# A change to a kernel

A Trainium2 kernel in Tile for eight cores. Each change is traced through the code before it is run; then its result is given, and at the end why.

## The inputs

From the reference program:

~~~python
kernel_name = 'mk_decoder_preln_d1_seqx_r4_f9f6ab'
~~~

The reference program's inputs, by name, type and shape, before any split over the cores:

~~~text
x: bfloat16 [8, 256, 256]
ctx_1024: bfloat16 [8, 256, 256]
L0_attn_Wq: bfloat16 [256, 256]
L0_attn_bq: bfloat16 [256]
L0_attn_Wk: bfloat16 [256, 256]
L0_attn_bk: bfloat16 [256]
L0_attn_Wv: bfloat16 [256, 256]
L0_attn_bv: bfloat16 [256]
L0_attn_Wo: bfloat16 [256, 256]
L0_attn_bo: bfloat16 [256]
L0_xattn_Wq: bfloat16 [256, 256]
L0_xattn_Wk: bfloat16 [256, 256]
L0_xattn_Wv: bfloat16 [256, 256]
L0_xattn_Wfc: bfloat16 [256, 256]
L0_ffn_gamma: bfloat16 [256]
L0_ffn_beta: bfloat16 [256]
L0_ffn_Wg: bfloat16 [8, 256]
L0_ffn_W1: bfloat16 [8, 256, 1024]
L0_ffn_b1: bfloat16 [8, 1024]
L0_ffn_W2: bfloat16 [8, 1024, 256]
L0_ffn_b2: bfloat16 [8, 256]
~~~

## The kernel

This version passes the check below. Lines that stand in the diff are not repeated here, as marked.

~~~python
import numpy as np
import ml_dtypes
from concourse import bass, mybir
F32 = mybir.dt.float32
BF = mybir.dt.bfloat16
I32 = mybir.dt.int32
U32 = mybir.dt.uint32
AF = mybir.ActivationFunctionType
OP = mybir.AluOpType
AX = mybir.AxisListType
ET = mybir.EngineType
P = 128
EPS = 1e-5
W = 256
def input_shard_spec():
    ax = ("core_a", "core_b", "hbm")
    return {"x": (ax, None, None), "ctx_1024": (ax, None, None)}
def kernel(tc, ins, outs):
    nc = tc.nc
    with (
        tc.sbuf_pool(name="sb", bufs=1) as sb,
        tc.sbuf_pool(name="rot", bufs=4) as rot,
        tc.psum_pool(name="ps", bufs=6) as ps,
    ):
        body(tc, nc, ins, outs[0], sb, rot, ps)
def body(tc, nc, ins, out, sb, rot, ps):
    V, S, G, T, SY = nc.vector, nc.scalar, nc.gpsimd, nc.tensor, nc.sync
    g = lambda n: ins["L0_" + n]
    cb_ = np.zeros((P, 392), np.float32)
    cb_[:, 0:128] = np.eye(128)
    cb_[:, 128:256] = np.kron(np.eye(8), np.ones((16, 16)))
    cb_[:, 256:264] = np.kron(np.eye(8), np.ones((16, 1)))
    cb_[:, 264:392] = np.triu(np.ones((128, 128)), 1)
    cdram = nc.inline_tensor(cb_.astype(ml_dtypes.bfloat16), name="consts_bf")
    iodram = nc.inline_tensor(np.tile(np.arange(1, W + 1), (P, 1)).astype(ml_dtypes.bfloat16), name="consts_io")
    def bank(dt=F32, shape=None):
        return ps.tile(shape or [P, 512], dt, name="bank", tag="bank")
    def ld(eng, name, shape, src, dt=BF):
        t = sb.tile(shape, dt, name=name)
        eng.dma_start(out=t[:], in_=src)
        return t
    nat = lambda ap: ap.rearrange("(t p) d -> p t d", p=P)
    row = lambda ap: ap.rearrange("(o d) -> o d", o=1)
    S.preload_act_table_set("natural_log_exp_and_others")
    with tc.manual_schedule():
        xs = ld(SY, "xs", [P, 2, 256], nat(ins["x"][0, :, :]))
        cst = ld(S, "cst", [P, 392], cdram[:, :])
        ident, ltri = cst[:, 0:128], cst[:, 264:392]
        wk_n = ld(SY, "wk_n", [P, 2, 256], nat(g("attn_Wk")[:, :]))
        wq_n = ld(SY, "wq_n", [P, 2, 256], nat(g("attn_Wq")[:, :]))
        wv_n = ld(SY, "wv_n", [P, 2, 256], nat(g("attn_Wv")[:, :]))
        cx = ld(SY, "cx", [P, 2, 256], nat(ins["ctx_1024"][0, :, :]))
        wo_n = ld(SY, "wo_n", [P, 2, 256], nat(g("attn_Wo")[:, :]))
        wkv = sb.tile([P, 2, 2, 256], BF, name="wkv")
        SY.dma_start(out=wkv[:, :, 0, :], in_=nat(g("xattn_Wk")[:, :]))
        SY.dma_start(out=wkv[:, :, 1, :], in_=nat(g("xattn_Wv")[:, :]))
        qm = sb.tile([P, 2, 2, 256], BF, name="qm")
        SY.dma_start(out=qm[:, :, 0, :], in_=nat(g("xattn_Wq")[:, :]))
        wfc = sb.tile([P, 2, 264], BF, name="wfc")
        SY.dma_start(out=wfc[:, :, 0:256], in_=nat(g("xattn_Wfc")[:, :]))
        iota = ld(SY, "iota", [P, W], iodram[:, :])
        ones = sb.tile([P, 512], BF, name="ones")
        V.memset(ones[:, 0:256], 1.0)
        brow = sb.tile([P, 4, 256], BF, name="brow")
        V.memset(brow[:], 0.0)
        V.memset(ones[:, 256:512], 1.0)
        vin = sb.tile([P, 256], BF, name="vin")
# ... lines 68 to 82 stand in the diff
            SY.dma_start(out=w1[e][:], in_=g("ffn_W1")[e, :, :].rearrange("(k p) f -> p k f", p=P))
            SY.dma_start(out=w2[e][:], in_=g("ffn_W2")[e, :, :].rearrange("(k p) d -> p k d", p=P))
# ... lines 85 to 91 stand in the diff
            t = sb.tile([P, 1], F32, name=name)
            V.memset(t[:], float(val))
            return t[:]
        LN16 = float(0.5 * np.log(65536.0))
        c_eps, c_eps10, c_ln16, c_den = cb("c_eps", EPS), cb("c_eps10", 1e-10 / 1.00001), cb("c_ln16", LN16), cb("c_den", 1e-6)
        def warm(n):
            pw = bank()
            for _ in range(n):
                T.matmul(pw[:], ones[:, 0:P], ones[:], start=True, stop=True)
        def transp(src, ts=(0, 1), pt=None):
            pt = pt or bank(BF, [P, 2, 256])
            for t in ts:
                for k in range(2):
                    T.transpose(pt[:, k, t * P:(t + 1) * P], src[:, t, k * P:(k + 1) * P], ident)
            return pt
        def rsq(dst, src, bias, tag):
            l = rot.tile(list(src.shape), F32, name="l", tag="rsq" + tag)
            S.activation(l[:], src, AF.Ln, bias=bias)
# ... lines 110 to 119 stand in the diff
            V.bn_stats(st[:], xs[:, t, :])
            sts.append(st)
# ... lines 122 to 127 stand in the diff
        S.copy(wkT[:], pt[:])
        pt = transp(wq_n)
# ... lines 130 to 185 stand in the diff
        bet = cols[:, :, 9]
# ... lines 187 to 200 stand in the diff
            for j, r in ((0, vs), (1, None)):
                for t in range(2):
                    rhs = ones[:, 0:P] if r is None else r[:, t, m * P:(m + 1) * P]
                    T.matmul(pz[:, m, j, :], ks[:, t, m * P:(m + 1) * P], rhs, start=(t == 0), stop=(t == 1))
# ... lines 205 to 213 stand in the diff
            junk = rot.tile([P, 256], F32, name="junk")
            S.activation(junk[:], pc[t][:, 0:256], AF.Square, accum_out=nk[:, t:t + 1])
        vvs = []
        for t in range(2):
            vv = rot.tile([P, 256], F32, name="vv")
            S.copy(vv[:], pc[t][:, 256:512])
# ... lines 220 to 229 stand in the diff
        for m in range(2):
            pn = bank(F32, [P, 2, 256])
            for j in (1, 0):
                T.matmul(pn[:, j, :], kvm[:, m, j, :], qT[:, m, :], start=True, stop=True)
# ... lines 234 to 269 stand in the diff
            px = bank()
# ... lines 271 to 288 stand in the diff
        nq = sb.tile([P, 2], F32, name="nq")
        rn = sb.tile([P, 2], F32, name="rn")
        s2 = sb.tile([P, 2], F32, name="s2")
        lg = T2("lg", 8, F32)
        r0 = T2("r0", 8, F32)
        pos_ = []
        for t in range(2):
            po = bank()
            tt = slice(t * P, (t + 1) * P)
            for c in range(2):
                T.matmul(po[:], xT[:, c, tt], qm[:, c, :, :].rearrange("p a b -> p (a b)"), start=(c == 0), stop=(c == 1))
            pos_.append(po)
        for c in range(2):
            V.tensor_tensor(xsq[:, c, :], xT[:, c, :], xT[:, c, :], OP.mult)
# ... lines 303 to 308 stand in the diff
            for j in range(2):
                for k in range(2):
                    T.matmul(pr[:, t, 0:8], cT[:, k, tt], gT[:, j, k, :], start=(j + k == 0), stop=False)
            for j in range(2):
                for k in range(2):
# ... lines 314 to 360 stand in the diff
            V.max(mx[:, t, :], lg[:, t, :])
        for t in range(2):
            V.max_index(ix[:, t, :], mx[:, t, :], lg[:, t, :])
        io8b = io8[:].unsqueeze(1).to_broadcast([P, 2, 8])
# ... lines 365 to 386 stand in the diff
        def load_counts(key):
            eng, et = engs[key]
            k1, kw, k2 = eng.to_reg(1), eng.to_reg(W), eng.to_reg(2)
            _, cnt = nc.values_load_multi_w_load_instructions(ci[0:1, :], engines=[et], min_val=1, max_val=256, skip_runtime_bounds_check_because=WHY)
            for e in range(8):
                r1[key, e], r2[key, e] = eng.shape_register(e), eng.shape_register(8 + e)
            u = [(k1, k1)] * 3
            for e in range(0, 8, 2):
                eng.move_shape(
                    [r1[key, e], r2[key, e], r1[key, e + 1], r2[key, e + 1]],
                    [s for c in (cnt[e], cnt[e + 1]) for s in ([(k1, c)] + u, [(k1, c), (kw, k2)] + u[:2])],
                )
        def d1(ap, key, e):
            return ap.shape_from_register(r1[key, e])
        def d2(ap, key, e):
            return ap.shape_from_register(r2[key, e])
        ye = [T2(f"ye{i}", W) for i in range(2)]
        for y in ye:
            G.memset(y[:], 0.0)
        fsel = sb.tile([P, 8, W], BF, name="fsel")
        G.tensor_copy(fsel[:], ident[:, 0:8].unsqueeze(2).to_broadcast([P, 8, W]))
        acc = ps.tile([P, 2, 256], F32, name="acc", tag="acc", bufs=1)
        def onehot(e):
            pm_ = rot.tile([P, 2, W], BF, name="pm", bufs=3)
            for t in range(2):
                V.tensor_scalar(pm_[:, t, :], iota[:], pos[:, t, e:e + 1], None, OP.is_equal)
            return pm_
        def gather_mm(e, pm_):
            px = bank(F32, [P, 2, W])
            for k in range(2):
                for t in range(2):
                    T.matmul(d1(px[:, k, :], "pe", e), z[:, t, k * P:(k + 1) * P], d1(pm_[:, t, :], "pe", e), start=(t == 0), stop=(t == 1))
            return px
        def gather_ev(e, px):
            xg = rot.tile([P, 2, W], BF, name="xg", bufs=2)
# ... lines 422 to 440 stand in the diff
                ph = bank(F32, [P, 2, W])
                T.matmul(d2(ph[:], "pe", e), b1t[:, e, :], d2(fsel[:, 2 * b:2 * b + 2, :], "pe", e), start=True, stop=False, skip_group_check=True)
                for j in range(2):
                    f = 2 * b + j
                    for k in range(2):
                        T.matmul(d1(ph[:, j, :], "pe", e), w1[e][:, k, f * P:(f + 1) * P], d1(xg[:, k, :], "pe", e), start=False, stop=(k == 1), skip_group_check=True)
                S.activation(d2(hh[:, 2 * b:2 * b + 2, :], "act", e), d2(ph[:], "act", e), AF.Gelu_apprx_tanh)
            return hh
        def l2(e, hh):
            py = bank(F32, [P, 2, W])
            for d in range(2):
# ... lines 452 to 538 stand in the diff
    every = sb.tile([P, 8, 512], BF, name="every")
    with tc.collective(replica_groups=[list(range(8))], shared_outs=[every[:]], sems=1) as cc:
        (recv,) = cc.sems
        cc.remote_dma_broadcast_einops(every[:], fin[:].rearrange("p t d -> p (t d)"), remote_sem=recv, repeat="R p f -> S p R f")
        cc.wait_inc(recv, 16, acquire=[every[:]])
    for b in range(8):
        SY.dma_start(out=out[b, :, :].rearrange("(t p) d -> p t d", p=P), in_=every[:, b, :].rearrange("p (t d) -> p t d", t=2))
~~~

## The check

Each version is built for the chip and then run in the instruction-level simulator with its race detector on. The run must end, and the outputs must be finite and agree with the reference within bounds. A version can fail by a data race, a semaphore race, a deadlock, NaN or inf, wrong values, a read of memory that it has not written, or a refusal by the build. The simulator fills memory that was never written with NaN and refuses most reads of bytes that still belong to an earlier tile. Tile gives a tile its slot at its first write; tiles of one tag take their slots in the order in which the code first writes them, while other ready work may be reordered; a deadlock over slots is found when the kernel is built. The race detector takes semaphore waits and drains, with what follows from them, as order. Queue order serves between TensorE's matmuls and transposes, except in the row-tile case below; on another engine it does not order a compute instruction's write after an earlier compute instruction's read, whatever the distance. It also counts as data races, when nothing orders them, two engines on one PSUM bank and 32-partition quadrant, reads included; two matmuls from different row tiles of one tiling mode into one bank and quadrant; and two Pool instructions in which different Q7 cores both read or both write the same 16 partitions, the cores being counted from each operand's start partition. A wait on an engine's compute instruction covers its earlier compute instructions. Most reads of SBUF or PSUM bytes last written under another tensor's name are refused, padding included.

## Change 1, to the kernel above

~~~diff
--- before.py
+++ after.py
@@ -68,15 +68,19 @@
         V.memset(vin[:], 0.0)
         b2n = sb.tile([P, 256], BF, name="b2n")
         V.memset(b2n[:], 0.0)
-        for i, n in enumerate(["attn_bk", "attn_bq", "attn_bv", "attn_bo"]):
+        b1t = sb.tile([P, 8, P], BF, name="b1t")
+        def brow_ld(i, n):
             G.dma_start(out=brow[0:1, i, :], in_=row(g(n)[:]))
+        brow_ld(0, "attn_bk")
         G.dma_start(out=vin[0:8, :], in_=g("ffn_Wg")[:, :])
         G.dma_start(out=vin[8:9, :], in_=row(g("ffn_gamma")[:]))
         G.dma_start(out=vin[9:10, :], in_=row(g("ffn_beta")[:]))
-        b1t = sb.tile([P, 8, P], BF, name="b1t")
+        brow_ld(2, "attn_bv")
+        brow_ld(1, "attn_bq")
+        brow_ld(3, "attn_bo")
         V.memset(b1t[:], 0.0)
+        G.dma_start(out=b2n[0:8, :], in_=g("ffn_b2")[:, :])
         G.dma_start(out=b1t[0:8, :, :], in_=g("ffn_b1")[:, :].rearrange("e (k f) -> k e f", f=P))
-        G.dma_start(out=b2n[0:8, :], in_=g("ffn_b2")[:, :])
         w1 = [sb.tile([P, 2, 1024], BF, name=f"w1_{e}") for e in range(8)]
         w2 = [sb.tile([P, 8, 256], BF, name=f"w2_{e}") for e in range(8)]
         for e in range(8):
@@ -85,7 +89,6 @@
         onef = sb.tile([P, P], F32, name="onef")
         V.memset(onef[:], 1.0)
         boc = sb.tile([P, 256], BF, name="boc")
-        V.memset(boc[:], 0.0)
         gate = sb.tile([P, 2, P], BF, name="gate")
         V.memset(gate[:], 0.0)
         def cb(name, val):
@@ -110,10 +113,11 @@
             S.activation(dst, l[:], AF.Exp, scale=-0.5)
         def T2(name, w=256, dt=BF):
             return sb.tile([P, 2, w], dt, name=name)
-        warm(6)
+        warm(5)
         mv = sb.tile([P, 2, 2], F32, name="mv")
         rstd = sb.tile([P, 2], F32, name="rstd")
-        h, hT, xc = T2("h"), T2("hT"), T2("xc")
+        h, xc = T2("h"), T2("xc")
+        hT = sb.tile([P, 2, 2, P], BF, name="hT")
         sts = []
         for t in range(2):
             st = rot.tile([P, 6], F32, name="st")
@@ -122,6 +126,8 @@
         for t in range(2):
             V.bn_aggr(mv[:, t, :], sts[t][:])
         rsq(rstd[:], mv[:, :, 1], c_eps, "a")
+        for t in range(2):
+            V.tensor_scalar(xc[:, t, :], xs[:, t, :], mv[:, t, 0:1], None, OP.subtract)
         wkT, wqT, wvT, woT, wocT = T2("wkT"), T2("wqT"), T2("wvT"), T2("woT"), T2("wocT")
         wfT, wxqT, cT = T2("wfT"), T2("wxqT"), T2("cT")
         pt = transp(wk_n)
@@ -130,56 +136,18 @@
         S.copy(wqT[:], pt[:])
         for t in range(2):
             V.tensor_scalar(h[:, t, :], xs[:, t, :], mv[:, t, 0:1], rstd[:, t:t + 1], OP.subtract, OP.mult)
-        ph_ = bank(BF, [P, 2, 256])
-        for t in range(2):
-            transp(h, (t,), ph_)
-            V.tensor_copy(hT[:, :, t * P:(t + 1) * P], ph_[:, :, t * P:(t + 1) * P])
-        pt = transp(wv_n)
-        S.copy(wvT[:], pt[:])
-        pt = transp(cx)
-        S.copy(cT[:], pt[:])
-        ks, vs, qT = T2("ks"), T2("vs"), T2("qT")
-        pk = [bank() for _ in range(2)]
-        pq = bank(F32, [P, 2, 256])
-        o1 = ones[:, 0:P]
-        for j, wT in ((0, wkT), (1, wvT)):
-            for t in range(2):
-                dst = pk[t][:, j * 256:(j + 1) * 256]
-                T.matmul(dst, o1, brow[:, 2 * j, :], start=True, stop=False)
-                for k in range(2):
-                    T.matmul(dst, hT[:, k, t * P:(t + 1) * P], wT[:, k, :], start=False, stop=(k == 1))
-        for m in range(2):
-            T.matmul(pq[:, m, :], brow[:, 1, m * P:(m + 1) * P], ones[:, 0:256], start=True, stop=False)
-            for k in range(2):
-                T.matmul(pq[:, m, :], wqT[:, k, m * P:(m + 1) * P], hT[:, k, :], start=False, stop=(k == 1))
-        e_ = T2("phi_e", dt=F32)
-        m_ = T2("phi_m", dt=F32)
-        for t in range(2):
-            V.tensor_scalar(m_[:, t, :], pk[t][:, 0:256], 0.0, None, OP.min)
-            S.activation(e_[:, t, :], m_[:, t, :], AF.Exp)
-        for t in range(2):
-            S.copy(vs[:, t, :], pk[t][:, 256:512])
-        eq, rq = T2("eq", dt=F32), T2("rq", dt=F32)
-        S.activation(rq[:], pq[:], AF.Relu, scale=-1.0)
-        S.activation(eq[:], rq[:], AF.Exp, scale=-1.0)
-        for t in range(2):
-            V.scalar_tensor_tensor(ks[:, t, :], pk[t][:, 0:256], 1.0, e_[:, t, :], OP.add, OP.max)
-        pto = transp(wo_n)
+        for t in range(2):
+            ph_ = bank(BF, [P, 2, P])
+            for k in range(2):
+                T.transpose(ph_[:, k, :], h[:, t, k * P:(k + 1) * P], ident)
+            V.tensor_copy(hT[:, t, :, :], ph_[:])
         small = ps.tile([P, 256], F32, name="small", tag="small", bufs=1)
         for k in range(2):
-            for c in range(2):
-                T.matmul(small[:, k:k + 1], wo_n[:, c, k * P:(k + 1) * P], ones[:, 0:1], start=(c == 0), stop=(c == 1))
-        for k in range(2):
             T.matmul(small[:, 16 + k * 10:26 + k * 10], vin[:, k * P:(k + 1) * P], ident[:, 0:10], start=True, stop=True)
-        pc = [bank() for _ in range(2)]
-        for t in range(2):
-            for k in range(2):
-                T.matmul(pc[t][:], cT[:, k, t * P:(t + 1) * P], wkv[:, k, :, :].rearrange("p a b -> p (a b)"), start=(k == 0), stop=(k == 1))
+        ptv = transp(wv_n)
         cols = sb.tile([P, 2, 10], F32, name="cols")
         V.tensor_copy(cols[:], small[:, 16:36].rearrange("p (k e) -> p k e", k=2))
-        wom = sb.tile([P, 2], F32, name="wom")
-        V.tensor_scalar(wom[:], small[:, 0:2], 1.0 / 256, None, OP.mult)
-        V.tensor_copy(woT[:], pto[:])
+        V.tensor_copy(wvT[:], ptv[:])
         gam = sb.tile([P, 2], F32, name="gam")
         gb = sb.tile([P, 2, 16], F32, name="gb")
         G.tensor_scalar(gam[:], cols[:, :, 8], float(1.00001 ** -0.5), None, OP.mult)
@@ -187,14 +155,59 @@
         for k in range(2):
             G.tensor_scalar(gb[:, k, 0:8], cols[:, k, 0:8], gam[:, k:k + 1], None, OP.mult)
             G.tensor_scalar(gb[:, k, 8:16], cols[:, k, 0:8], cols[:, k, 9:10], None, OP.mult)
-        for t in range(2):
-            G.tensor_scalar(xc[:, t, :], xs[:, t, :], mv[:, t, 0:1], None, OP.subtract)
-        bom = sb.tile([1, 8], F32, name="bom")
-        V.bn_stats(bom[:, 0:6], brow[0:1, 3, :])
-        V.bn_aggr(bom[:, 6:8], bom[:, 0:6])
-        V.tensor_scalar(boc[0:1, :], brow[0:1, 3, :], bom[:, 6:7], None, OP.subtract)
-        io8 = sb.tile([P, 8], F32, name="io8")
-        V.tensor_scalar(io8[:], iota[:, 0:8], -1.0, None, OP.add)
+        ks, vs, qT = T2("ks"), T2("vs"), T2("qT")
+        o1 = ones[:, 0:P]
+        pk = []
+        for t in range(2):
+            pk.append(bank())
+            for k in range(2):
+                T.matmul(pk[t][:, 0:256], hT[:, t, k, :], wkT[:, k, :], start=(k == 0), stop=False)
+            T.matmul(pk[t][:, 0:256], o1, brow[:, 0, :], start=False, stop=True)
+        ptc = transp(cx)
+        S.copy(cT[:], ptc[:])
+        pv = bank(F32, [P, 2, 256])
+        for t in range(2):
+            for k in range(2):
+                T.matmul(pv[:, t, :], hT[:, t, k, :], wvT[:, k, :], start=(k == 0), stop=False)
+            T.matmul(pv[:, t, :], o1, brow[:, 2, :], start=False, stop=True)
+        pq = bank(F32, [P, 2, 256])
+        for m in range(2):
+            for k in range(2):
+                T.matmul(pq[:, m, :], wqT[:, k, m * P:(m + 1) * P], hT[:, :, k, :], start=(k == 0), stop=False)
+            T.matmul(pq[:, m, :], brow[:, 1, m * P:(m + 1) * P], ones[:, 0:256], start=False, stop=True)
+        e_ = T2("phi_e", dt=F32)
+        m_ = T2("phi_m", dt=F32)
+        for t in range(2):
+            V.tensor_scalar(m_[:, t, :], pk[t][:, 0:256], 0.0, None, OP.min)
+            S.activation(e_[:, t, :], m_[:, t, :], AF.Exp)
+        eq, rq = T2("eq", dt=F32), T2("rq", dt=F32)
+        S.copy(vs[:], pv[:])
+        S.activation(rq[:], pq[:], AF.Relu, scale=-1.0)
+        S.activation(eq[:], rq[:], AF.Exp, scale=-1.0)
+        for t in range(2):
+            V.scalar_tensor_tensor(ks[:, t, :], pk[t][:, 0:256], 1.0, e_[:, t, :], OP.add, OP.max)
+        pto = transp(wo_n)
+        for k in range(2):
+            for c in range(2):
+                T.matmul(small[:, k:k + 1], wo_n[:, c, k * P:(k + 1) * P], ones[:, 0:1], start=(c == 0), stop=(c == 1))
+        pc = [bank() for _ in range(2)]
+        for t in range(2):
+            for k in range(2):
+                T.matmul(pc[t][:], cT[:, k, t * P:(t + 1) * P], wkv[:, k, :, :].rearrange("p a b -> p (a b)"), start=(k == 0), stop=(k == 1))
+        wom = sb.tile([P, 2], F32, name="wom")
+        V.tensor_copy(woT[:], pto[:])
+        V.tensor_scalar(wom[:], small[:, 0:2], 1.0 / 256, None, OP.mult)
+        bom = sb.tile([1, 1], F32, name="bom")
+        junkb = sb.tile([1, 256], F32, name="junkb")
+        V.scalar_tensor_tensor(junkb[:], brow[0:1, 3, :], 1.0 / 256, ones[0:1, 0:256], OP.mult, OP.mult, accum_out=bom[:])
+        for k in range(2):
+            G.tensor_scalar(wocT[:, k, :], woT[:, k, :], wom[:, k:k + 1], None, OP.subtract)
+        G.tensor_scalar(boc[0:1, :], brow[0:1, 3, :], bom[:], None, OP.subtract)
+        for k in range(2):
+            T.matmul(small[:, 48:64], onef[:], gb[:, k, :], start=(k == 0), stop=(k == 1))
+        gsb = sb.tile([P, 16], F32, name="gsb")
+        V.tensor_copy(gsb[:], small[:, 48:64])
+        cbias = gsb[:, 8:16]
         kvm = sb.tile([P, 2, 2, P], BF, name="kvm")
         pz = bank(F32, [P, 2, 2, P])
         for m in range(2):
@@ -205,9 +218,6 @@
         mask = cst[:, 128:256].unsqueeze(1).to_broadcast([P, 2, P])
         for m in range(2):
             V.tensor_tensor(kvm[:, m, :, :], pz[:, m, :, :], mask, OP.mult)
-        for k in range(2):
-            T.matmul(small[:, 48:64], onef[:], gb[:, k, :], start=(k == 0), stop=(k == 1))
-        ptf = transp(wfc[:, :, 0:256])
         nk = sb.tile([P, 2], F32, name="nk")
         rk = sb.tile([P, 2], BF, name="rk")
         for t in range(2):
@@ -220,10 +230,10 @@
             vvs.append(vv)
         for m in range(2):
             V.scalar_tensor_tensor(qT[:, m, :], pq[:, m, :], 1.0, eq[:, m, :], OP.add, OP.max)
-        gsb = sb.tile([P, 16], F32, name="gsb")
-        V.tensor_copy(gsb[:], small[:, 48:64])
-        cbias = gsb[:, 8:16]
         V.tensor_scalar(nk[:], nk[:], 1e-24, None, OP.max)
+        S.activation(nk[:], nk[:], AF.Ln, scale=65536.0)
+        S.activation(rk[:], nk[:], AF.Exp, scale=-0.5, bias=c_ln16)
+        ptf = transp(wfc[:, :, 0:256])
         oT = T2("oT")
         ld_, rd = T2("ld_", dt=F32), T2("rd", dt=F32)
         pns = []
@@ -234,36 +244,38 @@
             pns.append(pn)
         for m in range(2):
             S.activation(ld_[:, m, :], pns[m][:, 1, :], AF.Ln, bias=c_den)
+        for m in range(2):
             S.activation(rd[:, m, :], ld_[:, m, :], AF.Exp, scale=-1.0)
-        S.activation(nk[:], nk[:], AF.Ln, scale=65536.0)
-        S.activation(rk[:], nk[:], AF.Exp, scale=-0.5, bias=c_ln16)
-        for k in range(2):
-            G.tensor_scalar(wocT[:, k, :], woT[:, k, :], wom[:, k:k + 1], None, OP.subtract)
+        prod = T2("prod")
+        for t in range(2):
+            V.tensor_tensor(prod[:, t, :], pc[t][:, 0:256], vvs[t][:], OP.mult)
+        for m in range(2):
+            for t in range(2):
+                T.matmul(small[:, 96 + m:97 + m], prod[:, t, m * P:(m + 1) * P], rk[:, t:t + 1], start=(t == 0), stop=(t == 1))
+        ptx = transp(qm[:, :, 0, :])
         gcen = sb.tile([P, 2, 8], F32, name="gcen")
         gT = sb.tile([P, 2, 2, 8], BF, name="gT")
-        V.tensor_copy(wfT[:], ptf[:])
         for k in range(2):
             V.scalar_tensor_tensor(gcen[:, k, :], gsb[:, 0:8], -1.0 / 256, gb[:, k, 0:8], OP.mult, OP.add)
+        V.tensor_copy(wfT[:], ptf[:])
         V.tensor_copy(gT[:, 0, :, :], gcen[:])
+        kvc = sb.tile([P, 2], F32, name="kvc")
+        V.tensor_copy(kvc[:], small[:, 96:98])
         V.tensor_tensor(gT[:, 1, :, :], gcen[:], gT[:, 0, :, :], OP.subtract)
-        prod = T2("prod")
-        for t in range(2):
-            V.tensor_tensor(prod[:, t, :], pc[t][:, 0:256], vvs[t][:], OP.mult)
-        for m in range(2):
-            V.tensor_tensor(oT[:, m, :], pns[m][:, 0, :], rd[:, m, :], OP.mult)
-        for m in range(2):
-            for t in range(2):
-                T.matmul(small[:, 96 + m:97 + m], prod[:, t, m * P:(m + 1) * P], rk[:, t:t + 1], start=(t == 0), stop=(t == 1))
+        for m in range(2):
+            V.tensor_scalar(wxqT[:, m, :], ptx[:, m, :], kvc[:, m:m + 1], None, OP.mult)
         for m in range(2):
             for j in range(2):
                 for k in range(2):
                     T.matmul(small[:, 64 + m * 8:72 + m * 8], wfT[:, k, m * P:(m + 1) * P], gT[:, j, k, :], start=(j + k == 0), stop=(j + k == 2))
-        ptx = transp(qm[:, :, 0, :])
-        kvc = sb.tile([P, 2], F32, name="kvc")
-        V.tensor_copy(kvc[:], small[:, 96:98])
+        for m in range(2):
+            V.tensor_tensor(oT[:, m, :], pns[m][:, 0, :], rd[:, m, :], OP.mult)
         V.tensor_copy(wfc[:, :, 256:264], small[:, 64:80].rearrange("p (m e) -> p m e", m=2))
-        V.tensor_scalar(wxqT[:, 0, :], ptx[:, 0, :], kvc[:, 0:1], None, OP.mult)
-        S.mul(wxqT[:, 1, :], ptx[:, 1, :], kvc[:, 1:2])
+        pa = ps.tile([P, 2, 256], F32, name="pa", tag="acc", bufs=1)
+        for t in range(2):
+            T.matmul(pa[:, t, :], ident, xs[:, t, :], start=(t == 0), stop=False, skip_group_check=True)
+            T.matmul(pa[:, t, :], ident, cx[:, t, :], start=False, stop=False, skip_group_check=True)
+            T.matmul(pa[:, t, :], o1, brow[:, 3, :], start=False, stop=False, skip_group_check=True)
         xT, xsq = T2("x1cT"), T2("xsq")
         pxs = []
         for c in range(2):
@@ -271,18 +283,26 @@
             for t in range(2):
                 T.matmul(px[:, t * P:(t + 1) * P], xc[:, t, c * P:(c + 1) * P], ident, start=(t == 0), stop=False, skip_group_check=True)
             T.matmul(px[:, 0:256], boc[:, c * P:(c + 1) * P], ones[:, 0:256], start=False, stop=False, skip_group_check=True)
-            for m in range(2):
-                T.matmul(px[:, 0:256], wocT[:, m, c * P:(c + 1) * P], oT[:, m, :], start=False, stop=(m == 1), skip_group_check=True)
             pxs.append(px)
+        for m in range(2):
+            for c in range(2):
+                T.matmul(pxs[c][:, 0:256], wocT[:, m, c * P:(c + 1) * P], oT[:, m, :], start=False, stop=(m == 1), skip_group_check=True)
         V.tensor_copy(xT[:, 0, :], pxs[0][:, 0:256])
         S.copy(xT[:, 1, :], pxs[1][:, 0:256])
         mg = sb.tile([P, 2, 8], BF, name="mg")
+        pms = []
         for c in range(2):
-            pm = bank()
+            pm_ = bank()
             for m in range(2):
-                T.matmul(pm[:, 0:264], wxqT[:, m, c * P:(c + 1) * P], wfc[:, m, :], start=(m == 0), stop=(m == 1))
-            S.copy(qm[:, c, 1, :], pm[:, 0:256])
-            V.tensor_copy(mg[:, c, :], pm[:, 256:264])
+                T.matmul(pm_[:, 0:264], wxqT[:, m, c * P:(c + 1) * P], wfc[:, m, :], start=(m == 0), stop=(m == 1))
+            pms.append(pm_)
+        S.copy(qm[:, 0, 1, :], pms[0][:, 0:256])
+        V.tensor_copy(qm[:, 1, 1, :], pms[1][:, 0:256])
+        for c in range(2):
+            V.tensor_copy(mg[:, c, :], pms[c][:, 256:264])
+        for t in range(2):
+            for m in range(2):
+                T.matmul(pa[:, t, :], oT[:, m, t * P:(t + 1) * P], woT[:, m, :], start=False, stop=(m == 1), skip_group_check=True)
         x2 = T2("x2", dt=F32)
         z = T2("z")
         mv2 = sb.tile([P, 2, 2], F32, name="mv2")
@@ -303,6 +323,15 @@
         for t in range(2):
             for c in range(2):
                 T.matmul(small[:, 104 + t:105 + t], xsq[:, c, t * P:(t + 1) * P], ones[:, 0:1], start=(c == 0), stop=(c == 1))
+        y1 = T2("y1", dt=F32)
+        ve1 = sb.tile([P, 2], F32, name="ve1")
+        iv1 = sb.tile([P, 2], F32, name="iv1")
+        lb1 = sb.tile([P, 2], F32, name="lb1")
+        V.tensor_copy(y1[:], pa[:])
+        V.tensor_scalar(ve1[:], small[:, 104:106], 1.0 / 256, EPS, OP.mult, OP.add)
+        V.reciprocal(iv1[:], ve1[:])
+        S.activation(lb1[:], ve1[:], AF.Ln)
+        V.tensor_scalar(lb1[:], lb1[:], -0.5, LN16, OP.mult, OP.add)
         pr = small[:, 112:144].rearrange("p (t e) -> p t e", t=2)
         for t in range(2):
             tt = slice(t * P, (t + 1) * P)
@@ -314,47 +343,31 @@
                     T.matmul(pr[:, t, 0:8], xT[:, k, tt], gT[:, j, k, :], start=False, stop=(j + k == 2))
             for k in range(2):
                 T.matmul(pr[:, t, 8:16], xT[:, k, tt], mg[:, k, :], start=(k == 0), stop=(k == 1))
-        pa = ps.tile([P, 2, 256], F32, name="pa", tag="acc", bufs=1)
-        for t in range(2):
-            T.matmul(pa[:, t, :], ident, xs[:, t, :], start=(t == 0), stop=False, skip_group_check=True)
-            T.matmul(pa[:, t, :], ident, cx[:, t, :], start=False, stop=False, skip_group_check=True)
-            T.matmul(pa[:, t, :], o1, brow[:, 3, :], start=False, stop=False, skip_group_check=True)
-            for m in range(2):
-                T.matmul(pa[:, t, :], oT[:, m, t * P:(t + 1) * P], woT[:, m, :], start=False, stop=(m == 1), skip_group_check=True)
         for t in range(2):
             junk = rot.tile([P, 256], F32, name="junk")
             S.activation(junk[:], pos_[t][:, 0:256], AF.Square, accum_out=nq[:, t:t + 1])
-        y1 = T2("y1", dt=F32)
-        ve1 = sb.tile([P, 2], F32, name="ve1")
-        iv1 = sb.tile([P, 2], F32, name="iv1")
-        lb1 = sb.tile([P, 2], F32, name="lb1")
-        V.tensor_scalar(ve1[:], small[:, 104:106], 1.0 / 256, EPS, OP.mult, OP.add)
-        V.reciprocal(iv1[:], ve1[:])
-        S.activation(lb1[:], ve1[:], AF.Ln)
+        for t in range(2):
+            V.tensor_scalar(nq[:, t:t + 1], nq[:, t:t + 1], iv1[:, t:t + 1], 1e-24, OP.mult, OP.max)
+            S.activation(rn[:, t:t + 1], nq[:, t:t + 1], AF.Ln, scale=65536.0)
+            S.activation(rn[:, t:t + 1], rn[:, t:t + 1], AF.Exp, scale=-0.5, bias=lb1[:, t:t + 1])
         V.tensor_copy(r0[:], pr[:, :, 0:8])
-        V.tensor_copy(y1[:], pa[:])
-        V.tensor_scalar(lb1[:], lb1[:], -0.5, LN16, OP.mult, OP.add)
-        V.tensor_tensor(nq[:], nq[:], iv1[:], OP.mult)
-        V.tensor_scalar(nq[:], nq[:], 1e-24, None, OP.max)
-        S.activation(rn[:], nq[:], AF.Ln, scale=65536.0)
-        for t in range(2):
-            S.activation(rn[:, t:t + 1], rn[:, t:t + 1], AF.Exp, scale=-0.5, bias=lb1[:, t:t + 1])
         sts = []
         for t in range(2):
             V.scalar_tensor_tensor(x2[:, t, :], pos_[t][:, 256:512], rn[:, t:t + 1], y1[:, t, :], OP.mult, OP.add)
+        for t in range(2):
             st = rot.tile([P, 6], F32, name="st")
             V.bn_stats(st[:], x2[:, t, :])
             sts.append(st)
-        warm(8)
+        warm(6)
         for t in range(2):
             V.bn_aggr(mv2[:, t, :], sts[t][:])
         rsq(s2[:], mv2[:, :, 1], c_eps10, "b")
-        s3 = sb.tile([P, 2], F32, name="s3")
-        rsq(s3[:], mv2[:, :, 1], c_eps, "c")
         for t in range(2):
             V.scalar_tensor_tensor(r0[:, t, :], pr[:, t, 8:16], rn[:, t:t + 1], r0[:, t, :], OP.mult, OP.add)
         mx = T2("mx", 8, F32)
         ix = T2("ix", 8, U32)
+        io8 = sb.tile([P, 8], F32, name="io8")
+        V.tensor_scalar(io8[:], iota[:, 0:8], -1.0, None, OP.add)
         for t in range(2):
             V.scalar_tensor_tensor(lg[:, t, :], r0[:, t, :], s2[:, t:t + 1], cbias, OP.mult, OP.add)
         for t in range(2):
@@ -365,22 +378,25 @@
         oh = sb.tile([P, 2, 2, 8], F32, name="oh")
         for j in range(2):
             V.tensor_tensor(oh[:, j, :, :], io8b, ix[:, :, j:j + 1].to_broadcast([P, 2, 8]), OP.is_equal)
-        sel = T2("sel", 8)
-        V.tensor_tensor(sel[:], oh[:, 0, :, :], oh[:, 1, :, :], OP.add)
-        pp = small[:, 160:192]
+        cs = T2("cs", 24)
+        sel = cs[:, :, 16:24]
+        V.tensor_tensor(sel, oh[:, 0, :, :], oh[:, 1, :, :], OP.add)
+        pp = small[:, 160:208]
         T.matmul(pp[:, 0:8], ltri, sel[:, 0, :], start=True, stop=True)
         T.matmul(pp[:, 8:16], ltri, sel[:, 1, :], start=True, stop=False)
         T.matmul(pp[:, 8:16], ones[:, 0:P], sel[:, 0, :], start=False, stop=True)
         for t in range(2):
             T.matmul(pp[:, 16:24], ones[:, 0:P], sel[:, t, :], start=(t == 0), stop=(t == 1))
+        s3 = sb.tile([P, 2], F32, name="s3")
         nm = sb.tile([P, 2], F32, name="nm")
         V.tensor_scalar(nm[:], mx[:, :, 0], -1.0, None, OP.mult)
         for t in range(2):
             V.tensor_scalar(z[:, t, :], x2[:, t, :], mv2[:, t, 0:1], s2[:, t:t + 1], OP.subtract, OP.mult)
         pos = T2("pos", 8, F32)
-        V.scalar_tensor_tensor(pos[:], pp[:, 0:16].rearrange("p (t e) -> p t e", t=2), 1.0, sel[:], OP.add, OP.mult)
-        ci = sb.tile([1, 8], I32, name="ci")
-        V.tensor_scalar(ci[0:1, :], pp[0:1, 16:24], 1.0, None, OP.max)
+        V.scalar_tensor_tensor(pos[:], pp[:, 0:16].rearrange("p (t e) -> p t e", t=2), 1.0, sel, OP.add, OP.mult)
+        ci = sb.tile([1, 16], I32, name="ci")
+        V.tensor_scalar(ci[0:1, 0:8], pp[0:1, 16:24], 1.0, None, OP.max)
+        rsq(s3[:], mv2[:, :, 1], c_eps, "c")
         WHY = "sums of 0/1 selections of this core's 256 tokens"
         engs = {"pe": (T, ET.PE), "act": (S, ET.Activation), "dve": (V, ET.DVE)}
         r1, r2 = {}, {}
@@ -422,19 +438,6 @@
             for k in range(2):
                 V.tensor_scalar(d1(xg[:, k, :], "dve", e), d1(px[:, k, :], "dve", e), gam[:, k:k + 1], bet[:, k:k + 1], OP.mult, OP.add)
             return xg
-        def scat_w(e):
-            pw = rot.tile([P, 2, W], BF, name="pw", bufs=2)
-            for t in range(2):
-                V.tensor_scalar(pw[:, t, :], iota[:], pos[:, t, e:e + 1], gatef[:, t, e:e + 1], OP.is_equal, OP.mult)
-            return pw
-        def scat_t(e, pw):
-            pt = bank(BF, [P, 2, 2, P])
-            for j in range(2):
-                for t in range(2):
-                    T.transpose(pt[:, j, t, :], pw[:, t, j * P:(j + 1) * P], ident)
-            gs_ = rot.tile([P, 2, 2, P], BF, name="gs_", bufs=3)
-            S.copy(gs_[:], pt[:])
-            return gs_
         def l1(e, xg):
             hh = rot.tile([P, 8, W], BF, name="hh", bufs=2)
             for b in range(4):
@@ -452,87 +455,123 @@
                 for f in range(8):
                     T.matmul(d1(py[:, d, :], "pe", e), w2[e][:, f, d * P:(d + 1) * P], d1(hh[:, f, :], "pe", e), start=(f == 0), stop=(f == 7))
             V.tensor_copy(d2(ye[e % 2][:], "dve", e), d2(py[:], "dve", e))
-        def back_t(e):
-            pt = bank(BF, [P, 2, 256])
-            for j in range(2):
-                for d in range(2):
-                    T.transpose(pt[:, j, d * P:(d + 1) * P], ye[e % 2][:, d, j * P:(j + 1) * P], ident)
-            return pt
-        def back_ev(pt):
-            ys = rot.tile([P, 2, 256], BF, name="ys", bufs=2)
-            V.tensor_copy(ys[:], pt[:])
-            return ys
-        def back_mm(e, ys, gs_):
-            for t in range(2):
-                for j in range(2):
-                    T.matmul(acc[:, t, :], gs_[:, j, t, :], ys[:, j, :], start=False, stop=(e == 7 and j == 1), skip_group_check=True)
-        pm = [None] * 8
-        pw = [None] * 8
-        pm[0] = onehot(0)
+        yT = sb.tile([P, 2, 512 + W], BF, name="yT")
+        ys = sb.tile([P, 4, 256], BF, name="ys")
+        GT = sb.tile([P, 4, 2, P], BF, name="GT")
         ex = T2("ex", 8, F32)
         ssum = sb.tile([P, 2], F32, name="ssum")
         dn = sb.tile([P, 2], F32, name="dn")
         gt = sb.tile([P, 2, 2], F32, name="gt")
         gatef = T2("gatef", 8, F32)
+        gT2 = sb.tile([P, 2, P], BF, name="gT2")
+        posc = sb.tile([P, 2, 2, 2], F32, name="posc")
+        pw = [T2(f"pw{i}", W) for i in range(2)]
+        res = T2("res", dt=F32)
+        a3 = sb.tile([P, 2], F32, name="a3")
+        c3 = sb.tile([P, 2], F32, name="c3")
+        def gates_a():
+            V.scalar_tensor_tensor(dn[:], ssum[:], 1e-9, ex[:, :, 1], OP.mult, OP.add)
+            V.tensor_tensor_scan(cs[:, 0, 1:9], ones[:, 0:8], cs[:, 0, 16:24], 0.0, OP.mult, OP.add)
+            V.tensor_scalar(dn[:], dn[:], 1.0, None, OP.add)
+            V.tensor_tensor_scan(cs[:, 1, 1:9], ones[:, 0:8], cs[:, 1, 16:24], 0.0, OP.mult, OP.add)
+            V.reciprocal(gt[:, 0, :], dn[:])
+            for t in range(2):
+                T.matmul(pp[:, 24:32], ones[:, 0:P], cs[:, t, 0:8], start=(t == 0), stop=(t == 1))
+            V.tensor_tensor(gt[:, 1, :], gt[:, 0, :], ex[:, :, 1], OP.mult)
+            for t in range(2):
+                V.tensor_scalar(gatef[:, t, :], oh[:, 0, t, :], gt[:, 0, t:t + 1], None, OP.mult)
+            for t in range(2):
+                V.scalar_tensor_tensor(gate[:, t, 0:8], oh[:, 1, t, :], gt[:, 1, t:t + 1], gatef[:, t, :], OP.mult, OP.add)
+            V.tensor_copy(ci[0:1, 8:16], pp[0:1, 24:32])
+        def gates_b():
+            offs = sb.tile([P, 8], F32, name="offs")
+            V.tensor_copy(offs[:], pp[:, 24:32])
+            pq2 = T2("pq2", 8, F32)
+            pr2 = sb.tile([P, 2, 2, 8], F32, name="pr2")
+            V.tensor_tensor(pq2[:], pos[:], offs[:].unsqueeze(1).to_broadcast([P, 2, 8]), OP.add)
+            for j in range(2):
+                V.tensor_tensor(pr2[:, j, :, :], pq2[:], oh[:, j, :, :], OP.mult)
+            V.tensor_reduce(posc[:, 0, :, :], pr2[:], AX.X, OP.add)
+            V.tensor_scalar(posc[:, 1, :, :], posc[:, 0, :, :], -256.0, None, OP.add)
+        def scat(i):
+            for t in range(2):
+                tmp = rot.tile([P, 2, W], BF, name="ptmp", bufs=2)
+                for j in range(2):
+                    V.tensor_scalar(tmp[:, j, :], iota[:], posc[:, i, j, t:t + 1], gt[:, j, t:t + 1], OP.is_equal, OP.mult)
+                G.tensor_tensor(pw[i][:, t, :], tmp[:, 0, :], tmp[:, 1, :], OP.add)
+        def scat_t(i):
+            pt = bank(BF, [P, 2, 2, P])
+            for j in range(2):
+                for t in range(2):
+                    T.transpose(pt[:, j, t, :], pw[i][:, t, j * P:(j + 1) * P], ident)
+            S.copy(GT[:, 2 * i:2 * i + 2, :, :], pt[:])
+        def place(e):
+            V.tensor_copy(yT[:, :, bass.ds(off[e], W)], ye[e % 2][:])
+        def back(i):
+            pt = bank(BF, [P, 2, 256])
+            for j in range(2):
+                for d in range(2):
+                    T.transpose(pt[:, j, d * P:(d + 1) * P], yT[:, d, (2 * i + j) * P:(2 * i + j + 1) * P], ident)
+            V.tensor_copy(ys[:, 2 * i:2 * i + 2, :], pt[:])
+            return pt
+        def back_mm(i):
+            for t in range(2):
+                for j in range(2 * i, 2 * i + 2):
+                    T.matmul(acc[:, t, :], GT[:, j, t, :], ys[:, j, :], start=False, stop=(j == 3), skip_group_check=True)
+        pm = [None] * 8
+        pm[0] = onehot(0)
+        V.memset(cs[:, :, 0:1], 0.0)
         for t in range(2):
             S.activation(ex[:, t, :], mx[:, t, :], AF.Exp, bias=nm[:, t:t + 1], accum_out=ssum[:, t:t + 1])
+        S.preload_act_table_set("gelu_apprx_tanh_and_others")
         load_counts("pe")
         px = gather_mm(0, pm[0])
         load_counts("dve")
+        load_counts("act")
         xg = gather_ev(0, px)
-        load_counts("act")
         pm[1] = onehot(1)
         px = gather_mm(1, pm[1])
         xgn = gather_ev(1, px)
-        V.scalar_tensor_tensor(dn[:], ssum[:], 1e-9, ex[:, :, 1], OP.mult, OP.add)
-        V.tensor_scalar(dn[:], dn[:], 1.0, None, OP.add)
-        V.reciprocal(gt[:, 0, :], dn[:])
-        V.tensor_tensor(gt[:, 1, :], gt[:, 0, :], ex[:, :, 1], OP.mult)
-        for t in range(2):
-            V.tensor_scalar(gatef[:, t, :], oh[:, 0, t, :], gt[:, 0, t:t + 1], None, OP.mult)
-            V.scalar_tensor_tensor(gatef[:, t, :], oh[:, 1, t, :], gt[:, 1, t:t + 1], gatef[:, t, :], OP.mult, OP.add)
-        pw[0] = scat_w(0)
-        V.tensor_copy(gate[:, :, 0:8], gatef[:])
-        pm[2] = onehot(2)
-        res = T2("res", dt=F32)
-        a3 = sb.tile([P, 2], F32, name="a3")
-        c3 = sb.tile([P, 2], F32, name="c3")
-        gT2 = sb.tile([P, 2, P], BF, name="gT2")
-        gs_ = [None] * 8
-        ysl = [None] * 8
         for e in range(8):
             if 1 <= e < 7:
                 px = gather_mm(e + 1, pm[e + 1])
-            if e > 0:
-                pt = back_t(e - 1)
             hh = l1(e, xg)
             if e > 0:
                 if e < 7:
                     xgn = gather_ev(e + 1, px)
-                ysl[e - 1] = back_ev(pt)
-            else:
+                place(e - 1)
+            if e == 0:
+                gates_a()
+                pm[2] = onehot(2)
+                _, off = nc.values_load_multi_w_load_instructions(ci[0:1, 8:16], engines=[ET.DVE], min_val=0, max_val=512, skip_runtime_bounds_check_because=WHY)
+            elif e < 6:
+                pm[e + 2] = onehot(e + 2)
+            if e == 1:
+                gates_b()
                 for t in range(2):
                     T.matmul(small[:, t * P:(t + 1) * P], gate[:, t, :], ident, start=True, stop=True)
                 V.tensor_copy(gT2[:], small[:].rearrange("p (t c) -> p t c", t=2))
                 V.tensor_scalar(a3[:], s3[:], 1.0, None, OP.add)
                 V.tensor_tensor(c3[:], s3[:], mv2[:, :, 0], OP.mult)
+            if e == 2:
+                for t in range(2):
+                    T.matmul(acc[:, t, :], gT2[:, t, :], b2n[:], start=(t == 0), stop=False, skip_group_check=True)
+            if e in (2, 3):
+                scat(e - 2)
+            if e == 3:
                 for t in range(2):
                     G.tensor_scalar(res[:, t, :], x2[:, t, :], a3[:, t:t + 1], c3[:, t:t + 1], OP.mult, OP.subtract)
-            gs_[e] = scat_t(e, pw[e])
-            if e == 0:
-                for t in range(2):
-                    T.matmul(acc[:, t, :], gT2[:, t, :], b2n[:], start=(t == 0), stop=False, skip_group_check=True)
-            else:
-                back_mm(e - 1, ysl[e - 1], gs_[e - 1])
-            if e < 7:
-                pw[e + 1] = scat_w(e + 1)
-            if 2 <= e + 2 < 8 and pm[e + 2] is None:
-                pm[e + 2] = onehot(e + 2)
+            if e in (4, 5):
+                scat_t(e - 4)
+            if e == 7:
+                back(0)
             l2(e, hh)
+            if e == 7:
+                back_mm(0)
             xg = xgn
-        pt = back_t(7)
-        ysl[7] = back_ev(pt)
-        back_mm(7, ysl[7], gs_[7])
+        place(7)
+        back(1)
+        back_mm(1)
         fin = T2("fin")
         for t in range(2):
             V.tensor_tensor(fin[:, t, :], acc[:, t, :], res[:, t, :], OP.add)
~~~

### Trace

1. Hunks in order.
   - @@68: bias loads reordered on the Pool queue; `b1t` is declared earlier; `b2n` loads before `b1t`.
   - @@85: `V.memset(boc[:], 0.0)` is removed.
   - @@110–130: `warm(5)`; `hT` becomes `[P, 2, 2, P]`, indexed (t, k); `xc` moves to VectorE; one bank per `ph_`; `wvT` moves to VectorE; `small[:, 16:36]` is written earlier.
   - @@187: K, V, Q projections are rewritten with banks `pk`, `pv`, `pq`; `bom` becomes `[1, 1]` by `accum_out`; `wocT` and the row-0 write of `boc` go to Pool.
   - @@205–271: normalisation reordered; `pa` (tag acc) opens early; `wxqT` on VectorE; the `boc` matmul stays.
   - @@303–360: `y1`, `ve1`, `lb1`, `rn` reordered; `warm(6)`.
   - @@365: `cs` `[P, 2, 24]` holds `sel` at 16:24; `pp` widens to 160:208; `ci` grows to 16.
   - @@422–538: per-expert scatter is replaced by `yT` (768 columns), `off`, `place`, `scat`, `back`.

2. @@68. Does `b1t` get its memset before the load? `V.memset(b1t[:], 0.0)` stands before `G.dma_start(out=b1t[0:8, ...])`. `b2n`, `vin` and `brow` keep their memsets, and each tile's writers are tracked. Closed.

3. @@85 with @@187 and @@271. Who writes `boc` now? The old code had `V.memset(boc[:], 0.0)` over 128 partitions, then a VectorE write of row 0. The new code has one writer: `G.tensor_scalar(boc[0:1, :], brow[0:1, 3, :], bom[:], None, OP.subtract)`, which is partition 0, 256 columns. The reader is unchanged: `T.matmul(px[:, 0:256], boc[:, c * P:(c + 1) * P], ones[:, 0:256], ...)`, whose stationary operand is `[128, 128]`.
   - At c=0 it takes partitions 0..127, columns 0..127; at c=1, columns 128..255. In both, partitions 1..127 have no writer.
   - Does another line fill them? The lines left out of the listing there stand in the diff; those of 85 to 91 include `onef`, `gate` and `boc`, and only the first two keep a memset. No added line has `memset(boc`.
   - Could the read be harmless? The moving operand `ones[:, 0:256]` is 1.0 on all partitions, by `V.memset(ones[:, 0:256], 1.0)`. The Trainium skill states that a matmul computes `lhsT.T @ rhs`, so all 128 contraction rows enter the sum. The 127 unwritten rows, NaN here, would therefore, if the read is let through, reach every element of `px[:, 0:256]`, then `xT`, the logits and the output.
   - Ordering cannot help: there is no write to order. This is a read of bytes never written, on every schedule and every core.

4. `hT`. For t=0, k=0, the transpose of `h[:, 0, 0:128]` lands in `ph_[:, 0, :]`, then `hT[:, 0, :, :]`. `pk` uses `hT[:, t, k, :]` as `[128, 128]` stationary. `pq` takes `hT[:, :, k, :]`, 2 runs of 128, against an output of 256 columns: counts agree, token order is t-major. Whether the builder takes a `[P, 2, 128]` operand against a `[P, 256]` output is not settled by a printed line, so no verdict rests on it.

5. Bias matmuls now come last in `pk`, `pv`, `pq`. With k=0 `start=True`, k=1 and bias without, each group is finished before the next start in its bank, so the bits cleared by the next start cost no open sum. `pv` t=1 starts only after t=0 stopped. Closed.

6. `small`. New writers: `pp[:, 24:32]` is columns 184:192, t=0 start, t=1 add, consecutive in the code. The groups at 0:2, 48:64, 64:80, 96:98 and 104:106 are each consecutive too. At e=1 the gate transposes overwrite all 256 columns; `ci[0:1, 8:16]` in `gates_a` and `offs` in `gates_b` are copied earlier, and Tile serialises two engines on one bank within a tensor. Closed by `V.tensor_copy(offs[:], pp[:, 24:32])` standing first.

7. Bank tag, 6 slots. Around the projections: `pk` 2, `ptc`, `pv`, `pq`, `pto`, with `ptc` evacuated before `pv` is needed. Near the readout: `pc` 2, `ptf`, `pn` 2 and `ptx` make six; `pq` is released by the `qT` write before `pn`, and `pc` by `prod` before `ptx`. The `pxs` tiles can take the `pc` slots. With `small` and `acc` the total is 8 banks. `pa` is read by `y1` before `acc` is first written at e=2. No cycle.

8. `pa` opens with `start=(t == 0)` only; t=1 finds cleared bits and overwrites with its first matmul, and later ones add. The `oT` matmuls follow in the same bank, alone. Right.

9. Offsets. `cs[:, t, 0]` is 0 by `V.memset(cs[:, :, 0:1], 0.0)`; 1:9 is the scan of `sel`; summed over tokens, `off[0]` = 0 and `off[e]` is the count of earlier experts. Selections total 512, and each count is at most 256. `place(0)` fills columns 0..255; `off[7]` = 512 − count, at least 256, and at most 512, so its last column is at most 767 of 768. Each successive window begins within or right after the earlier one, so 0..511 is written before `back(1)`. `back(0)` at e=7 follows `place(6)`, and expert 7 cannot own columns below 256. The junk of an empty expert before expert 7 is overwritten by the next `place`; that of an empty expert 7 lands in columns from 512 on, which `back` does not read. `yT` needs no memset, in contrast to `boc`.

10. `scat`: `posc` for i=0 is 1..512, for i=1 shifted by 256, and `iota` is 1..256, exact in bf16. `GT[:, 2i + j, t, :]` pairs with `ys[:, 2i + j, :]`. `ye` columns past a count stay finite by `G.memset(y[:], 0.0)`. Pool sees only SBUF operands in `tmp` and `pw`. `hh` and `xg` are as before.

11. ACT: `S.preload_act_table_set("gelu_apprx_tanh_and_others")` stands after the last `Exp`; afterwards only copies and Gelu run. The Trainium skill says copy stands in every set.

12. Weighing. One fault is certain: the removed `V.memset(boc[:], 0.0)` leaves partitions 1..127 without a writer, while the `px` matmul contracts over all 128. It is met before routing, ahead of all the expert code. The forecast is that the run stops, or is marked, at this read of never-written memory; a NaN in the result would be its consequence, so that is the second choice.

Verdict before the run: it reads memory that it has not written, or goes out of bounds (chance of passing: 4 in 100).

### Result

The version read memory that it had not written, or went out of bounds.

~~~text
concourse.bass_interp.WorkerFailure: Worker process crashed during simulation: 1 (exit code 1), 2 (exit code 1), 3 (exit code 1), 4 (exit code 1), 5 (exit code 1), 6 (exit code 1), 7 (exit code 1), 8 (exit code 1)
Worker 1 raised RuntimeError: Attempt to read data for sbuf tensor boc_183 (id: 39) accessed memory that's partially uninitialized
(The other workers' errors are in this exception's `raised`, and on stderr.)
~~~

## Trying a fix

Step 3 found it: `boc_183` is `boc`, partly uninitialised because partitions 1 to 127 lost their memset. The widened `ci` repeats the slip: `load_counts` still reads `ci[0:1, :]`, 16 values, before `gates_a` writes 8:16. Restore the memset; read only 0:8.

~~~diff
--- before.py
+++ after.py
@@ -90,4 +90,5 @@
         V.memset(onef[:], 1.0)
         boc = sb.tile([P, 256], BF, name="boc")
+        V.memset(boc[:], 0.0)
         gate = sb.tile([P, 2, P], BF, name="gate")
         V.memset(gate[:], 0.0)
@@ -404,5 +405,5 @@
             eng, et = engs[key]
             k1, kw, k2 = eng.to_reg(1), eng.to_reg(W), eng.to_reg(2)
-            _, cnt = nc.values_load_multi_w_load_instructions(ci[0:1, :], engines=[et], min_val=1, max_val=256, skip_runtime_bounds_check_because=WHY)
+            _, cnt = nc.values_load_multi_w_load_instructions(ci[0:1, 0:8], engines=[et], min_val=1, max_val=256, skip_runtime_bounds_check_because=WHY)
             for e in range(8):
                 r1[key, e], r2[key, e] = eng.shape_register(e), eng.shape_register(8 + e)
~~~

All 128 rows of `boc` become finite, and Tile orders the Pool write of row 0 after the memset. The counts need only `cnt[0]` to `cnt[7]`, so reading 0:8 loses nothing and avoids the eight values written later. No space or slot is added. The remaining risk is in the code never reached so far: the dynamic `yT` windows, the new gate sums and the reused `acc` bank. The offsets recount correctly, so a pass is likely. Chance of passing: 83 in 100.

The patched version passed the check.

The run confirms that the patched version passes; it was not run on a chip. The memset cures the fault, since the 127 rows now add zeros. It gives up only the removal of that one line. The same memset on Pool, before the row-0 write, is another place. The narrower `ci` load was tested only together with it, so the run proves neither hunk alone.

## Why change 1 failed

The rule comes from the message, which refuses a read of unwritten bytes, and from the Trainium skill page on TensorE, by which a matmul computes `lhsT.T @ rhs`. Before the change, `V.memset(boc[:], 0.0)` protected the matmul, and an 8-wide `ci`, written whole, protected `load_counts`.

By the code, the second fault falls under the same rule: a load of a whole tile reads every value in it, used or not, so when a tile is widened, each old load of the whole tile must be narrowed, or the new part must be written before it. By the code only `cnt[0]` to `cnt[7]` are used, so the eight unwritten values would change no result; the narrower load answers the check's ban on reading unwritten bytes, not a wrong value.

With `ones` at 1.0 everywhere, leftover SBUF bytes in the 127 rows of `boc` would be added to every element of `px[:, 0:256]`. A chip would therefore compute from stale data and likely give wrong values (not run).

The trace in hindsight. The forecast was right, by the right cause. Step 3 decided it, and its 127 rows recount correctly.

Two points went wrong. Step 1 says that `wocT` goes to Pool, but the old code already computed it with `G.tensor_scalar`; it only moves earlier. Step 1 also notes that `ci` grows to 16, yet no step compared this with the unchanged `load_counts`, whose three calls all stand before `gates_a`. Step 12 therefore counts one fault too few. The run stopped at `boc` and did not report the second; the first try found it from the code.

The recounts hold: six bank slots plus `small` and `acc` make 8; `pp[:, 24:32]` is columns 184:192; the last `place` column is at most 767 of 768.

Step 4 left open whether the builder takes `hT[:, :, k, :]` against a 256-column output. The patched version keeps that line and passed, so it does. Step 3 read the omitted lines 85 to 91 through the diff, which prints them.

To carry over. When a change removes a memset from a tile whose later write covers only some partitions, compare the partitions of every matmul that reads it with the partitions still written. A matmul sums over all the partitions of its operands, so the unwritten rows enter the result. When a change widens a tile, recheck each unchanged line that reads the whole of it.
